# A change to a kernel

A Trainium2 kernel in raw Bass. Each change is traced through the code before it is run; then its result is given, and at the end why.

## The inputs

From the reference program:

~~~python
kernel_name = 'mk_gnn_preln_d1_gnn_r8_a946c1'
~~~

The reference program's inputs, by name, type and shape:

~~~text
x: float32 [12500, 256]
src: int32 [212500]
dst: int32 [212500]
L0_gnn_g0: float32 [256]
L0_gnn_b0: float32 [256]
L0_gnn_W1a: float32 [256, 256]
L0_gnn_b1a: float32 [256]
L0_gnn_g1: float32 [256]
L0_gnn_bt1: float32 [256]
L0_gnn_W1b: float32 [256, 256]
L0_gnn_b1b: float32 [256]
L0_gnn_W2a: float32 [256, 256]
L0_gnn_b2a: float32 [256]
L0_gnn_g2: float32 [256]
L0_gnn_bt2: float32 [256]
L0_gnn_W2b: float32 [256, 256]
L0_gnn_b2b: float32 [256]
~~~

## The kernel

This version passes the check below. Parts that the changes do not touch are left out, as marked.

~~~python
import math
from contextlib import ExitStack
import concourse.bass as bass
from concourse import mybir
P = 128
N = 12500
D = 256
E = 212500
KC = D // P
LN_EPS = 1e-5
BN_EPS = 1e-5
NB = (N + P - 1) // P
NPAD = NB * P
LAST = N - (NB - 1) * P
CH = 7
NCH = NB // CH
LB = NCH // 2
NPAIR = NB // 2
PB = 4
G = 8
GE = G * P
NG = (E + GE - 1) // GE
TAIL = E - (NG - 1) * GE
R = 4
RW = 272
DP = 260
NALL = NG * NB
NC_G = (NG + P - 1) // P
FAR = 1.0e6
PLAIN = 24
FIRST = PLAIN * GE
STEP = 64
STRIDE = GE + STEP
REACH = 95
WIN = STRIDE + 2 * REACH
SHIFTS = 8
NGR = 197
NODES_PER_GROUP = GE * N / E
FIRST_NODE = FIRST * N / E
NODE_TOL = 32
BASE_MAX = float(N - 100)
LEAST = [max(STEP * (g - PLAIN) + FIRST_NODE - NODE_TOL - REACH, g * NODES_PER_GROUP - P) for g in range(NGR)]
MOST = [LEAST[g] + 2 * NODE_TOL + 2 ** SHIFTS for g in range(NGR)]
BLOCK_END = [max(g for g in range(NGR) if LEAST[g] < P * (b + 1)) for b in range(NB)]
BLOCKS_AFTER = [[b for b in range(NB) if BLOCK_END[b] == g] for g in range(NGR)]
BLOCKS_REACHED = [min(NB, int(MOST[g] // P) + 2) for g in range(NGR)]
SLOT = [g % R if g < NGR else R - 2 + (g - NGR) % 2 for g in range(NG)]
SLOT_BEFORE = [max([h for h in range(g) if SLOT[h] == SLOT[g]], default=None) for g in range(NG)]
QUADS = NGR // R
PREP_GROUPS = [(max(PLAIN, c * P), min(NGR, (c + 1) * P)) for c in range(NC_G)]
PREP_STAGES = SHIFTS + 8
PREP_AT = [{i + 2: i for i in range(PREP_STAGES)}, {2 * i + 40: i for i in range(PREP_STAGES)}]
assert NB % (2 * CH) == 0 and TAIL < GE and NG < NC_G * P
assert E - N + FIRST_NODE + NODE_TOL <= NGR * GE and STEP + 2 * REACH < 2 ** SHIFTS
assert len(BLOCKS_AFTER[NGR - 1]) == 2 and max(len(x) for x in BLOCKS_AFTER[:NGR - 1]) == 1
assert max(PREP_AT[0]) < PLAIN - R and max(PREP_AT[1]) < P - R
F32 = mybir.dt.float32
I32 = mybir.dt.int32
ALU = mybir.AluOpType
ACT = mybir.ActivationFunctionType
def build(nc, x, src, dst, g0, b0, W1a, b1a, g1, bt1, W1b, b1b, W2a, b2a, g2, bt2, W2b, b2b, out):
    tables = [nc.dram_tensor(f"node_rows_{i}", (NPAD, D), F32, kind="Internal").ap() for i in range(2)]
    layers = [(W1a, b1a, g1, bt1, W1b, b1b), (W2a, b2a, g2, bt2, W2b, b2b)]
    ctx = ExitStack()
    with ctx:
        def sb(name, shape, dt=F32):
            return ctx.enter_context(nc.sbuf_tensor(name, shape, dt))
        def pb(name, shape):
            return ctx.enter_context(nc.psum_tensor(name, shape, F32))
        def sem(name):
            return ctx.enter_context(nc.semaphore(name))
        acc = sb("acc", [P, (NB + 1) * DP])
        rows = sb("rows", [P, R * G * RW])
        def ring_rows(i, width):
            at = i * NC_G * (GE + 1)
            return rows[:, at:at + NC_G * width].rearrange("p (c e) -> p c e", e=width)
        dst_full = ring_rows(0, GE + 1)
        dst_given = dst_full[:, :, 0:GE]
        node_steps, src_rows, src_above = [ring_rows(i, GE) for i in range(1, 4)]
        edge_ints = sb("edge_ints", [P, NC_G * GE], I32)
# ... lines 81 to 85 left out
        work = sb("work", [P, 2 * NC_G * GE])
        dst_rows = work[:, 0:NC_G * GE].rearrange("p (c e) -> p c e", e=GE)
        edge_tmp = work[:, NC_G * GE:2 * NC_G * GE].rearrange("p (c e) -> p c e", e=GE)
        feat_major = work[:, 4 * D:(4 + CH) * D].rearrange("p (u k f) -> p u k f", k=KC, f=P)
        pre_relu = work[:, (4 + CH) * D:(6 + CH) * D].rearrange("p (u f) -> p u f", f=D)
        WIN_DST, WIN_TMP = 6 * D, 6 * D + WIN + 1
        work_ints = work[:, :].bitcast(I32)
        sp_rows = work[:, 0:2 * DP].rearrange("p (u w) -> p u w", w=DP)
        sp_src = edge_ints[:, NG * G:NG * G + NC_G * P].rearrange("p (c e) -> p c e", e=P)
        win_dst = work_ints[:, WIN_DST:WIN_DST + WIN + 1]
        win_tmp = work_ints[:, WIN_TMP:WIN_TMP + WIN]
        win_src = window_ints[:, 0:WIN]
        group_dst = work[:, WIN_DST:WIN_DST + GE]
        group_tmp = work[:, WIN_TMP:WIN_TMP + GE]
        group_src = window_ints[:, :].bitcast(F32)[:, 0:GE]
# ... lines 101 to 136 left out
        ln_mv = sb("ln_mv", [P, LB, CH, 2])
        ln_var = sb("ln_var", [P, LB, CH])
        ln_root = sb("ln_root", [P, LB, CH])
        ln_half = sb("ln_half", [P, CH])
        ln_scale = sb("ln_scale", [P, LB, CH])
        ln_bias = sb("ln_bias", [P, LB, CH])
        bn_stats = sb("bn_stats", [P, KC, NB * 6])
        bn_mv = sb("bn_mv", [P, KC, 2])
        bn_rstd = sb("bn_rstd", [P, KC])
        bn_scale = sb("bn_scale", [P, KC])
        bn_shift = sb("bn_shift", [P, KC])
        bn_var = sb("bn_var", [P, KC])
        bn_root = sb("bn_root", [P, KC])
# ... lines 150 to 172 left out
        bn_rooted = sem("bn_rooted")
        ln_ready = sem("ln_ready")
        h_ready = sem("h_ready")
        table_stored = sem("table_stored")
        src_transposed = sem("src_transposed")
        src_ready = sem("src_ready")
        sp_landed = sem("sp_landed")
        rest_marked = sem("rest_marked")
        src_plain = sem("src_plain")
        windows_loaded = sem("windows_loaded")
        windows_free = sem("windows_free")
        prep_step = sem("prep_step")
        prep_ready = sem("prep_ready")
# ... lines 186 to 197 left out
        sum_transposed = sem("sum_transposed")
        sum_taken = sem("sum_taken")
        z_done = sem("z_done")
        z_kept = sem("z_kept")
        z_measured = sem("z_measured")
        bn_step = sem("bn_step")
        bn_inverted = sem("bn_inverted")
        bn_fold = sem("bn_fold")
        act_ready = sem("act_ready")
        y_done = sem("y_done")
        y_biased = sem("y_biased")
        y_out = sem("y_out")
        x_again = [sem(f"x_again{i}") for i in range(2)]
        out_stored = sem("out_stored")
        def block_of(b):
            return acc[:, bass.ds(b * DP, D)]
        def half_block(b, k):
            return acc[:, bass.ds(b * DP + k * P, P)]
        def chunk_of(c):
            return acc[:, c * (CH * DP):(c + 1) * (CH * DP)].rearrange("p (k f) -> p k f", f=DP)[:, :, 0:D]
        def dram_chunk(dram, c):
            return dram[c * (CH * P):(c + 1) * (CH * P), :].rearrange("(k p) f -> p k f", p=P)
        def short_chunk(dram, sbuf):
            first = (NCH - 1) * CH * P
            cut = first + (CH - 1) * P
            return ((dram[first:cut, :].rearrange("(k p) f -> p k f", p=P), sbuf[:, 0:CH - 1, :]),
                    (dram[cut:N, :], sbuf[0:LAST, CH - 1, :]))
        def x_slot(i):
            return rows[:, i * CH * D:(i + 1) * CH * D].rearrange("p (k f) -> p k f", f=D)
        def at(table, i):
            return table[0:1, bass.ds(i, 1)]
        def tile_of(slot, t, width):
            return rows[:, (slot * G + t) * RW:(slot * G + t) * RW + width]
        EDGE_PIECES = ((0, P), (P, 64), (P + 64, NG - 1 - P - 64), (NG - 1, 1))
        EDGE_DMAS = 2 * len(EDGE_PIECES) + 1 + 4
        LOW, REST, FULL = FIRST - REACH, P - PLAIN, NGR - 1 - P
        WINDOW_DMAS = (4, 4)
        CONST_DMAS = 6 + 8
        BN = 4
        POOL_LOADED = 4
        POOL_SETUP = 7
        SETUP_CHECKED = 19
        SETUP_LANES = SETUP_CHECKED + 3 + NC_G
        SETUP_FOLDED = SETUP_LANES + 5 + NC_G + 2
        PREP_ROUNDS = 5
        def landed(layer, g):
            before = layer * SLOT.count(SLOT[g]) + SLOT[0:g].count(SLOT[g])
            return (before + 1) * 16
        def edge_rows(of, at, step, n, width):
            return bass.AP(of.tensor, of.offset + at, [[step, n], [1, width]])
        block = ctx.enter_context(nc.Block())
        @block.sync
        def _(sp):
            for c in range(LB):
                sp.dma_start(chunk_of(c), dram_chunk(x, c)).then_inc(x_loaded[c], 16)
            sp.wait_ge(pool_consts, 1)
            for of, to, width in ((dst, dst_int, GE + 1), (src, src_int, GE)):
# ... lines 255 to 258 left out
            for c in range(LB - 1):
                sp.wait_ge(x_loaded[c], 16)
                sp.dma_start(chunk_of(LB + c), dram_chunk(x, LB + c)).then_inc(x_loaded[c], 16)
            sp.wait_ge(x_loaded[LB - 1], 16)
            for dram, sbuf in short_chunk(x, chunk_of(NCH - 1)):
                sp.dma_start(sbuf, dram).then_inc(x_loaded[LB - 1], 16)
            def store_rows(t, c, done, count):
                sp.wait_ge(done, count)
                sp.dma_start(dram_chunk(tables[t], c), chunk_of(c)).then_inc(table_stored, 16)
            for c in range(NCH):
                store_rows(0, c, h_ready, c + 1)
            for i, (wa, _, _, _, wb, bb) in enumerate(layers):
                sp.dma_start(w_a[i][:, :, :], wa.rearrange("(k p) f -> p k f", p=P)).then_inc(consts_loaded, 16)
                sp.dma_start(w_b[i][:, :, :], wb.rearrange("(k p) f -> p k f", p=P)).then_inc(consts_loaded, 16)
                sp.dma_start(bias_b[i][:, :], bb.partition_broadcast(P)).then_inc(consts_loaded, 16)
            for i, v in enumerate((g0, b0, b1a, g1, bt1, b2a, g2, bt2)):
# ... lines 275 to 277 left out
            for of, to, width in ((dst, win_dst, WIN + 1), (src, win_src, WIN)):
                sp.dma_start(to[0:PLAIN, 0:width], edge_rows(of, 0, STRIDE, PLAIN, width)).then_inc(windows_loaded, 16)
                sp.dma_start(to[PLAIN:P, 0:width], edge_rows(of, LOW, STRIDE, REST, width)).then_inc(windows_loaded, 16)
            sp.wait_ge(windows_free, 1)
            for of, to, width in ((dst, win_dst, WIN + 1), (src, win_src, WIN)):
                at_row = LOW + REST * STRIDE
                sp.dma_start(to[0:FULL, 0:width], edge_rows(of, at_row, STRIDE, FULL, width)).then_inc(windows_loaded, 16)
                at_row += FULL * STRIDE
                sp.dma_start(to[FULL:FULL + 1, 0:E - at_row], edge_rows(of, at_row, STRIDE, 1, E - at_row)
                             ).then_inc(windows_loaded, 16)
            sp.wait_ge(src_plain, 1)
            sp.wait_ge(table_stored, 16 * NCH)
            _, found = nc.values_load_multi_w_load_instructions(sp_src[40:41, 0, 0:32], engines=(mybir.EngineType.SP,), min_val=0, max_val=N - 1)
            for i, v in enumerate(found):
                sp.dma_start(sp_rows[i:i + 1, 0, 0:D], tables[0][bass.ds(v, 1), :]).then_inc(sp_landed, 16)
            sp.wait_ge(sp_landed, 16 * 32)
            for c in range(NCH):
                store_rows(1, c, y_out, (c + 1) * CH)
            sp.wait_ge(groups_done, NG + NGR)
            def load_again(c):
                sp.dma_start(x_slot(c % 2), dram_chunk(x, c)).then_inc(x_again[c % 2], 16)
            load_again(0)
            load_again(1)
            for c in range(NCH):
                sp.wait_ge(y_out, NB + (c + 1) * CH)
                if c < NCH - 1:
                    sp.dma_start(dram_chunk(out, c), chunk_of(c)).then_inc(out_stored, 16)
                if c < NCH - 3:
                    load_again(c + 2)
                if c == NCH - 3:
                    for dram, sbuf in short_chunk(x, x_slot(1)):
                        sp.dma_start(sbuf, dram).then_inc(x_again[1], 16)
            for dram, sbuf in short_chunk(out, chunk_of(NCH - 1)):
                sp.dma_start(dram, sbuf).then_inc(out_stored, 16)
            sp.wait_ge(out_stored, 16 * (NCH + 1))
        @block.gpsimd
        def _(pool):
            pool.memset(dst_int[:, NC_G - 1, :], N)
            pool.memset(src_int[:, NC_G - 1, :], 0)
            pool.memset(window_ends[:, :, :], N)
            pool.memset(block_of(NB), 0.0)
# ... lines 319 to 324 left out
            pool.memset(ones[:, :], 1.0)
            pool.memset(acc[:, :].rearrange("p (b f) -> p b f", f=DP)[:, :, D:D + 1], 1.0).then_inc(pool_consts, 1)
            done = 0
            def setup(ins):
                nonlocal done
                ins.then_inc(pool_setup, 1)
                done += 1
# ... lines 332 to 338 left out
            pool.wait_ge(pool_setup, done)
            setup(pool.tensor_tensor(node_steps, dst_given, dst_full[:, :, 1:GE + 1], ALU.subtract))
            setup(pool.tensor_tensor(src_above, src_rows, dst_given, ALU.subtract))
            pool.wait_ge(pool_setup, done)
            setup(pool.tensor_tensor(dst_rows, node_steps, node_steps, ALU.mult))
            assert done == POOL_SETUP
            pool.tensor_copy(sp_src, src_rows[:, :, (G - 1) * P:G * P])
            pool.wait_ge(setup_done, SETUP_FOLDED - 2)
            pool.wait_ge(src_ready, 1)
            pool.memset(rows[:, :].rearrange("p (t w) -> p t w", w=RW)[:, :, D:D + 1], 1.0).then_inc(pool_consts, 1)
            pool.wait_ge(pool_consts, 3)
            def gather(layer):
                pool.wait_ge(table_stored, 16 * NCH * (layer + 1))
                for g in range(NG):
                    slot, before = SLOT[g], SLOT_BEFORE[g]
                    if layer == 0 and g in (PLAIN, P):
                        pool.wait_ge(src_plain, 1 if g == PLAIN else 2)
                    if layer == 0 and g == NGR:
                        pool.wait_ge(rest_marked, 1)
                    if before is not None:
                        pool.wait_ge(groups_done, layer * NG + before + 1)
                    for j in range(G):
                        if before is not None and before >= NGR:
                            pool.wait_ge(tile_landed[slot][j], landed(layer, before))
                        elif before is None and layer and slot >= R - 2:
                            pool.wait_ge(tile_landed[slot][j], landed(0, max(h for h in range(NG) if SLOT[h] == slot)))
                        limits = dict(bounds_check=NPAD - 1, oob_is_err=False) if g >= NGR else {}
                        pool.indirect_dma_start(
                            tile_of(slot, j, D), None, tables[layer][:, :],
                            bass.IndirectOffsetOnAxis(src_all[:, g * G + j:g * G + j + 1], 0), **limits
                        ).then_inc(tile_landed[slot][j], 16)
            gather(0)
            gather(1)
            for slot in range(R - 2, R):
                for j in range(G):
                    pool.wait_ge(tile_landed[slot][j], landed(1, max(h for h in range(NG) if SLOT[h] == slot)))
        @block.tensor
        def _(pe):
            pe.sem_inc(y_done, CH)
            pe.sem_inc(sum_transposed, 2)
            pe.wait_ge(pool_setup, POOL_LOADED)
            def tiles_to_columns(rows_of):
                for c in range(NC_G):
                    for j in range(G):
                        bank = pair_ps[c * (G // 4) + j // 4]
                        mm = pe.transpose(bank[:, (j % 4) * P:(j % 4 + 1) * P], rows_of[:, c, j * P:(j + 1) * P], ident[:, :])
                return mm
            tiles_to_columns(src_rows).then_inc(src_transposed, 1)
            pe.wait_ge(setup_done, SETUP_CHECKED)
            pe.matmul(agg_ps[1][:, 0:8], ones[:, :], checks[:, :], start=True, stop=True).then_inc(setup_products, 1)
# ... lines 389 to 400 left out
            def transpose_pair(q):
                pe.wait_ge(h_ready, (2 * q + 1) // CH + 1)
                if q >= PB:
                    pe.wait_ge(pair_measured, q - PB + 1)
                for u in range(2):
                    for k in range(KC):
                        at_col = (k * 2 + u) * P
                        mm = pe.transpose(pair_ps[q % PB][:, at_col:at_col + P], half_block(2 * q + u, k), ident[:, :])
                mm.then_inc(transposed, 1)
            def shift_product():
                pe.wait_ge(bn_step, BN)
                for k in range(KC):
                    mm = pe.matmul(set_ps[0:1, 0:D], bn_shift[:, k:k + 1], w_a[0][:, k, :], start=(k == 0), stop=(k == KC - 1))
                mm.then_inc(setup_products, 1)
            def walk(layer):
                width = D + 1 if layer == 0 else D
                def sum_group(g):
                    pe.wait_ge(onehot_ready, layer * NGR + g + 1)
                    for t in range(G):
                        pe.wait_ge(tile_landed[g % R][t], landed(layer, g))
                        mm = pe.matmul(agg_ps[g % 2][:, 0:width], onehot[:, g % 2, t, :], tile_of(g % R, t, width),
                                       start=(t == 0), stop=(t == G - 1))
                    mm.then_inc(groups_done, 1)
                def prep_product(c, i):
                    pe.wait_ge(prep_ready, c * (PREP_ROUNDS + 1) + i + 1)
                    if i == 0:
                        pe.matmul(set_ps[:, 0:P], ones[:, :], diag[:, 0, c, :], start=True, stop=False, skip_group_check=True)
                        mm = pe.matmul(set_ps[0:1, P:2 * P], first_block[:, c:c + 1], ident[:, :], start=False, stop=True,
                                       skip_group_check=True)
                    else:
                        of = group_dst if i < 3 else group_src
                        for j in range(4):
                            first = ((i - 1) % 2 * 4 + j) * P
                            mm = pe.transpose(set_ps[:, j * P:(j + 1) * P], of[:, first:first + P], ident[:, :])
                    mm.then_inc(prep_products, 1)
                def transpose_sum(b, par):
                    pe.wait_ge(sum_taken, b + (layer * NB + 1))
                    for k in range(KC):
                        mm = pe.transpose(tr_ps[par][:, k * P:(k + 1) * P], half_block(b, k), ident[:, :])
                    if layer == 0:
                        mm = pe.matmul(tr_ps[par][0:1, D:D + P], acc[:, b * DP + D:b * DP + D + 1], ident[:, :],
                                       start=True, stop=True)
                    mm.then_inc(sum_transposed, 1)
                def first_product(b, par):
                    pe.wait_ge(sum_taken, b + (layer * NB + 3))
                    pe.wait_ge(z_kept, b + (layer * NB + 1))
                    if layer == 0:
                        pe.wait_ge(setup_done, SETUP_FOLDED + 1)
                    for o in range(KC):
                        to, last = mm_ps[par][:, o * P:(o + 1) * P], o == KC - 1
                        for k in range(KC):
                            mm = pe.matmul(to, w_a[layer][:, k, o * P:(o + 1) * P], feat_major[:, par, k, :],
                                           start=(o == 0 and k == 0), stop=(last and k == KC - 1 and layer == 1),
                                           skip_group_check=True)
                        if layer == 0:
                            mm = pe.matmul(to, shift_row[0:1, o * P:(o + 1) * P], degree_row[0:1, par, :], start=False,
                                           stop=last, skip_group_check=True)
                    mm.then_inc(z_done, 1)
                def sum_complete(b):
                    pe.wait_ge(sums_added, 2 * (layer * NGR + BLOCK_END[b] + 1))
                with pe.If(pe.value_load(is_general[0:1, 0:1], min_val=0, max_val=1) == 0):
                    for g in range(NGR + 2):
                        if g < NGR:
                            sum_group(g)
                        for c in range(NC_G if layer == 0 else 0):
                            i = PREP_AT[c].get(g, 0) - (PREP_STAGES - PREP_ROUNDS)
                            if i >= 0:
                                prep_product(c, i)
                        for b in BLOCKS_AFTER[g - 2] if g >= 2 else []:
                            first_product(b, b % 2)
                        for b in BLOCKS_AFTER[g - 1] if 1 <= g <= NGR else []:
                            sum_complete(b)
                            transpose_sum(b, b % 2)
                    pe.sem_inc(groups_done, NG - NGR)
                with pe.If(pe.value_load(is_general[0:1, 0:1], min_val=0, max_val=1) == 1):
                    def sum_pair(n, slot, j, count):
                        pe.wait_ge(pairs_added, n + 1)
                        pe.wait_ge(pairs_placed, n + 1)
                        for t in range(G):
                            pe.wait_ge(tile_landed[slot][t], count)
                            mm = pe.matmul(agg_ps[j][:, 0:width], onehot[:, j, t, :], tile_of(slot, t, width),
                                           start=(t == 0), stop=(t == G - 1))
                        mm.then_inc(pairs_done, 1)
# ... lines 484 to 501 left out
            def second_product(layer):
                for b in range(NB):
                    m = layer * NB + b
                    pe.wait_ge(act_ready, m + 1)
                    pe.wait_ge(y_biased, m + 1)
                    for k in range(KC):
                        mm = pe.matmul(mm_ps[b % 2][:, 0:D], feat_major[:, b % CH, k, :], w_b[layer][:, k, :],
                                       start=(k == 0), stop=(k == KC - 1))
                    mm.then_inc(y_done, 1)
# ... lines 511 to 519 left out
        def _(act):
            act.wait_ge(pool_consts, 1)
            act.dma_start(first_node[:, :], dst[FIRST:FIRST + 1].partition_broadcast(P)).then_inc(edges_loaded, 16)
            def ends_of(at, step, n, apart, count):
                return bass.AP(dst.tensor, dst.offset + at, [[step, n], [apart, count]])
            at_row = LOW + REST * STRIDE
            for to, of in ((window_ends[0:PLAIN, 0, :], ends_of(0, GE, PLAIN, GE - 1, 2)),
                           (window_ends[PLAIN:P, 0, :], ends_of(LOW, STRIDE, REST, WIN - 1, 2)),
                           (window_ends[0:FULL, 1, :], ends_of(at_row, STRIDE, FULL, WIN - 1, 2)),
                           (window_ends[FULL:FULL + 1, 1, 0:1], ends_of(at_row + FULL * STRIDE, STRIDE, 1, 1, 1))):
                act.dma_start(to, of, allow_slow_non_contiguous=True).then_inc(edges_loaded, 16)
            act.sem_inc(z_kept, 2)
            act.sem_inc(sum_taken, 2)
            def ln_root_of(i, k):
                act.wait_ge(ln_measured, i * LB + (k + 1))
                act.activation(ln_root[:, k, :], ln_var[:, k, :], ACT.Sqrt).then_inc(ln_rooted, 1)
            def normalize(i, k):
                act.wait_ge(ln_ready, i * LB + (k + 1))
                for u in range(CH):
                    b = i * (LB * CH) + (k * CH + u)
                    ins = act.activation(block_of(b), block_of(b), ACT.Relu,
                                         bias=ln_bias[:, k, u:u + 1], scale=ln_scale[:, k, u:u + 1])
                ins.then_inc(h_ready, 1)
            for i in range(2):
# ... lines 544 to 547 left out
                normalize(i, LB - 1)
            def bn_root_of(which):
                act.wait_ge(bn_step, which * BN + 2)
                act.activation(bn_root[:, :], bn_var[:, :], ACT.Sqrt).then_inc(bn_rooted, 1)
            act.wait_ge(src_transposed, 1)
            for c in range(NC_G):
                n = min(P, NG - c * P)
# ... lines 555 to 558 left out
            ins.then_inc(src_ready, 1)
            act.wait_ge(consts_loaded, 16 * CONST_DMAS)
            bn_root_of(0)
            def add_self(layer):
                width = D + 1 if layer == 0 else D
                act.wait_ge(self_ready, 2)
                act.wait_ge(table_stored, 16 * NCH * (layer + 1))
                for b in range(NB):
                    if layer == 0:
                        act.wait_ge(transposed, b // 2 + 1)
                    to = acc[:, b * DP:b * DP + width]
                    act.activation(to, to, ACT.Identity, scale=self_scale[:, b:b + 1]).then_inc(self_added, 1)
            def dense(layer):
                bias_a = vec[:, 2 + 3 * layer, :]
                add_self(layer)
                def take_sum(b):
                    act.wait_ge(sum_transposed, layer * NB + b + 3)
                    if layer == 0 and b == 0:
                        act.wait_ge(bn_step, BN)
                    if layer == 0:
                        act.copy(degree_row[0:1, b % 2, :], tr_ps[b % 2][0:1, D:D + P])
                        for k in range(KC):
                            ins = act.activation(feat_major[:, b % 2, k, :], tr_ps[b % 2][:, k * P:(k + 1) * P], ACT.Identity,
                                                 scale=bn_scale[:, k:k + 1])
                    else:
                        ins = act.copy(feat_major[:, b % 2, :, :].rearrange("p k f -> p (k f)"), tr_ps[b % 2][:, 0:D])
                    ins.then_inc(sum_taken, 1)
                def keep_z(b):
                    act.wait_ge(z_done, layer * NB + b + 1)
                    for k in range(KC):
                        ins = act.activation(half_block(b, k), mm_ps[b % 2][:, k * P:(k + 1) * P], ACT.Identity,
                                             bias=bias_a[:, k:k + 1])
                    ins.then_inc(z_kept, 1)
                for b in range(NB):
                    take_sum(b)
                    keep_z(b)
                bn_root_of(layer + 1)
                act.wait_ge(bn_step, (2 + layer) * BN)
                for b in range(NB):
                    act.wait_ge(y_done, layer * NB + b + 1)
                    for k in range(KC):
                        ins = act.activation(feat_major[:, b % CH, k, :], half_block(b, k), ACT.Relu,
                                             bias=bn_shift[:, k:k + 1], scale=bn_scale[:, k:k + 1])
                    ins.then_inc(act_ready, 1)
# ... lines 603 to 605 left out
        def _(dve):
            dve.sem_inc(pairs_added, 2)
            dve.sem_inc(y_biased, 2)
            def inverse_root(stage, r, half, var, root, before, done):
                if stage == 0:
                    dve.reciprocal(r, root).then_inc(newton_step, 1)
                if stage == 1:
                    dve.wait_ge(newton_step, before + 1)
                    dve.scalar_tensor_tensor(half, var, -0.5, r, ALU.mult, ALU.mult).then_inc(newton_step, 1)
                if stage == 2:
                    dve.wait_ge(newton_step, before + 2)
                    dve.tensor_tensor(half, half, r, ALU.mult).then_inc(newton_step, 1)
                if stage == 3:
                    dve.wait_ge(newton_step, before + 3)
                    dve.scalar_tensor_tensor(r, half, 1.5, r, ALU.add, ALU.mult).then_inc(done, 1)
            def ln_measure(i, k):
                dve.wait_ge(x_loaded[k], i * (32 if k == LB - 1 else 16) + 16)
                for u in range(CH):
                    ins = dve.bn_stats(ln_stats[:, u, :], block_of(i * (LB * CH) + (k * CH + u)))
# ... lines 625 to 633 left out
            def ln_finish(i, k, stage):
                if stage == 0:
                    dve.wait_ge(ln_rooted, i * LB + (k + 1))
                if stage < 4:
                    inverse_root(stage, ln_scale[:, k, :], ln_half[:, :], ln_var[:, k, :], ln_root[:, k, :],
                                 i * (3 * LB) + 3 * k, ln_scaled)
                if stage == 4:
                    dve.wait_ge(ln_scaled, i * LB + (k + 1))
                    dve.scalar_tensor_tensor(ln_bias[:, k, :], ln_mv[:, k, :, 0], -1.0, ln_scale[:, k, :],
                                             ALU.mult, ALU.mult).then_inc(ln_ready, 1)
# ... lines 644 to 649 left out
            def setup(ins):
                nonlocal done
                ins.then_inc(setup_done, 1)
                done += 1
# ... lines 654 to 708 left out
            dve.wait_ge(self_ready, 1)
            dve.tensor_scalar(self_scale[:, :], self_tmp[:, :], regular[:, 0:1], 1.0, ALU.mult, ALU.add).then_inc(self_ready, 1)
            dve.wait_ge(setup_products, 3)
            dve.tensor_scalar(in_second[:, :], agg_ps[0][:, 0:NG], part_col[:, 0:1], None, ALU.is_gt)
# ... lines 713 to 718 left out
                for h in range(G // 4):
                    of = pair_ps[c * (G // 4) + h][:, :].rearrange("p (j g) -> p j g", g=P)
                    ins = dve.tensor_copy(to[:, h * 4:h * 4 + 4, :], of[:, :, 0:n])
            ins.then_inc(walk_ready, 1)
            def measure(half, b):
                for k in range(KC):
                    ins = dve.bn_stats(bn_stats[:, k, bass.ds(b * 6, 6)], half(k))
                return ins
            def measure_pair(q):
                dve.wait_ge(transposed, q + 1)
                width = 2 * P if q < NPAIR - 1 else P + LAST
                measure(lambda k: pair_ps[q % PB][:, k * 2 * P:k * 2 * P + width], q).then_inc(pair_measured, 1)
            def scale_and_shift(which, gamma, beta):
                for k in range(KC):
                    ins = dve.bn_aggr(bn_mv[:, k, :], bn_stats[:, k, 0:(NB if which else NPAIR) * 6])
                ins.then_inc(bn_step, 1)
                base = which * BN
                dve.wait_ge(bn_step, base + 1)
                dve.tensor_scalar(bn_var[:, :], bn_mv[:, :, 1], BN_EPS, None, ALU.add).then_inc(bn_step, 1)
                dve.wait_ge(bn_rooted, which + 1)
                for stage in range(4):
                    inverse_root(stage, bn_rstd[:, :], bn_half[:, :], bn_var[:, :], bn_root[:, :], 3 * (NCH + which),
                                 bn_inverted)
                dve.wait_ge(bn_inverted, which + 1)
                dve.tensor_tensor(bn_scale[:, :], bn_rstd[:, :], gamma, ALU.mult).then_inc(bn_step, 1)
                dve.wait_ge(bn_step, base + 3)
                dve.scalar_tensor_tensor(bn_shift[:, :], bn_mv[:, :, 0], -1.0, bn_scale[:, :], ALU.mult, ALU.mult
                                         ).then_inc(bn_fold, 1)
                dve.wait_ge(bn_fold, which + 1)
                dve.tensor_tensor(bn_shift[:, :], bn_shift[:, :], beta, ALU.add).then_inc(bn_step, 1)
                dve.wait_ge(bn_step, base + 4)
            def shift_of_h():
                dve.wait_ge(consts_loaded, 16 * CONST_DMAS)
                dve.wait_ge(pair_measured, NPAIR)
                scale_and_shift(0, vec[:, 0, :], vec[:, 1, :])
                dve.wait_ge(setup_products, 5)
                dve.tensor_copy(shift_row[:, :], set_ps[0:1, 0:D]).then_inc(setup_done, 1)
            def place(layer, g):
                dve.tensor_tensor(onehot[:, g % 2, :, :],
                                  dst_all[:, g * G:(g + 1) * G].unsqueeze(2).to_broadcast([P, G, P]),
                                  lane_ps[:, 0:P].unsqueeze(1).to_broadcast([P, G, P]),
                                  ALU.is_equal).then_inc(onehot_ready, 1)
            steps = 0
            def prep(c, stage):
                lo, hi = PREP_GROUPS[c]
                lanes = slice(lo - c * P, hi - c * P)
                def step(ins):
                    nonlocal steps
                    ins.then_inc(prep_step, 1)
                    steps += 1
                def after():
                    dve.wait_ge(prep_step, steps)
                def tiles_from_columns(to, h):
                    of = set_ps[:, :].rearrange("p (j g) -> p j g", g=P)[:, :, lanes]
                    return dve.tensor_copy(to[:, lo * G:hi * G].rearrange("p (g j) -> p j g", j=G)[:, h * 4:h * 4 + 4, :], of)
# ... lines 774 to 838 left out
            def mark_rest():
                rest = src_all[:, NGR * G:NG * G]
                dve.wait_ge(src_ready, 1)
                dve.tensor_scalar(rest, rest, beyond[:, 0:1], None, ALU.add).then_inc(rest_marked, 1)
            def begin_walk(layer):
                with dve.If(dve.value_load(is_general[0:1, 0:1], min_val=0, max_val=1) == 0):
                    place(layer, 0)
                    place(layer, 1)
            def walk(layer):
                width = D + 1 if layer == 0 else D
                def add_group(g):
                    col = dve.value_load(at(group_col, g), min_val=0, max_val=(NB - 1) * DP)
                    dve.wait_ge(groups_done, layer * NG + g + 1)
                    dve.wait_ge(sums_added, 2 * (layer * NGR + g))
                    dve.wait_ge(self_added, layer * NB + BLOCKS_REACHED[g])
                    for of, lanes in ((col, in_first), (col + DP, in_second)):
                        to = acc[:, bass.ds(of, width)]
                        dve.scalar_tensor_tensor(to, agg_ps[g % 2][:, 0:width], lanes[:, g:g + 1], to,
                                                 ALU.mult, ALU.add).then_inc(sums_added, 1)
                def measure_kept(b):
                    dve.wait_ge(z_kept, b + (layer * NB + 3))
                    return measure(lambda k: half_block(b, k), b)
                with dve.If(dve.value_load(is_general[0:1, 0:1], min_val=0, max_val=1) == 0):
                    for g in range(NGR + 4):
                        if g < NGR:
                            add_group(g)
                            if g + 2 < NGR:
                                place(layer, g + 2)
                            for c in range(NC_G if layer == 0 else 0):
                                if g in PREP_AT[c]:
                                    prep(c, PREP_AT[c][g])
                        for b in BLOCKS_AFTER[g - 4] if g >= 4 else []:
                            if b < NB - 1:
                                measure_kept(b)
                with dve.If(dve.value_load(is_general[0:1, 0:1], min_val=0, max_val=1) == 1):
                    dve.wait_ge(self_added, (layer + 1) * NB)
                    if layer == 0:
                        dve.wait_ge(windows_loaded, 16 * WINDOW_DMAS[0])
                        dve.sem_inc(windows_free, 1)
                        dve.sem_inc(src_plain, NC_G)
                        dve.wait_ge(windows_loaded, 16 * sum(WINDOW_DMAS))
                    with dve.Fori(0, NG) as g:
                        with dve.Fori(0, NB // 2) as i:
                            for j in range(2):
                                dve.scalar_tensor_tensor(
                                    onehot[:, j, :, :],
                                    dst_all[:, bass.ds(g * G, G)].unsqueeze(2).to_broadcast([P, G, P]),
                                    block_start[:, bass.ds(i * 2 + j, 1)],
                                    iota_row[:, :].unsqueeze(1).to_broadcast([P, G, P]),
                                    ALU.subtract, ALU.is_equal).then_inc(pairs_placed, 1)
                            for j in range(2):
                                n = g * NB + i * 2 + (layer * NALL + j)
                                dve.wait_ge(pairs_done, n + 1)
                                dve.wait_ge(pairs_added, n + 2)
                                to = acc[:, bass.ds((i * 2 + j) * DP, width)]
                                dve.tensor_tensor(to, to, agg_ps[j][:, 0:width], ALU.add).then_inc(pairs_added, 1)
                    dve.wait_ge(pairs_added, (layer + 1) * NALL + 2)
                    with dve.Fori(0, NB - 1) as b:
                        measure_kept(b)
                dve.wait_ge(z_kept, (layer + 1) * NB + 2)
                measure(lambda k: half_block(NB - 1, k)[:, 0:LAST], NB - 1).then_inc(z_measured, 1)
            def dense(layer):
                dve.wait_ge(z_measured, layer + 1)
                scale_and_shift(layer + 1, vec[:, 3 + 3 * layer, :], vec[:, 4 + 3 * layer, :])
                for b in range(NB):
                    par, c, u = b % 2, b // CH, b % CH
                    if layer == 1 and u == 0:
                        dve.wait_ge(x_again[c % 2], 16 * (c // 2 + 1 + (c == NCH - 1)))
                    dve.wait_ge(y_done, layer * NB + b + 1 + CH)
                    dve.tensor_tensor(pre_relu[:, par, :], mm_ps[par][:, 0:D], bias_b[layer][:, :], ALU.add
                                      ).then_inc(y_biased, 1)
                    dve.wait_ge(y_biased, layer * NB + b + 3)
                    if layer == 0:
                        dve.tensor_scalar(block_of(b), pre_relu[:, par, :], 0.0, None, ALU.max).then_inc(y_out, 1)
                    else:
                        dve.scalar_tensor_tensor(block_of(b), pre_relu[:, par, :], 0.0, x_slot(c % 2)[:, u, :],
                                                 ALU.max, ALU.add).then_inc(y_out, 1)
            dve.wait_ge(walk_ready, 1)
            begin_walk(0)
# ... lines 918 to 926 left out
_INS = ["x", "src", "dst"] + [f"L0_gnn_{n}" for n in
                              ("g0", "b0", "W1a", "b1a", "g1", "bt1", "W1b", "b1b", "W2a", "b2a", "g2", "bt2", "W2b", "b2b")]
def kernel(**inputs):
# ... lines 930 to 934 left out
    for name in _INS:
        a = np.ascontiguousarray(inputs[name])
        arrays[f"in_{name}"] = a
        aps.append(nc.dram_tensor(f"in_{name}", a.shape, mybir.dt.from_np(a.dtype), kind="ExternalInput").ap())
    out = nc.dram_tensor("out_0", (N, D), F32, kind="ExternalOutput").ap()
# ... lines 940 to 943 left out
~~~

## The check

Each version is built for the chip and then run in the instruction-level simulator with its race detector on. The run must end, and the outputs must be finite and agree with the reference within bounds. A version can fail by a data race, a semaphore race, a deadlock, NaN or inf, wrong values, a read of memory that it has not written, or a refusal by the build. The simulator fills memory that was never written with NaN and refuses most reads of bytes that still belong to an earlier tile. The race detector takes semaphore waits and drains, with what follows from them, as order. Queue order serves between TensorE's matmuls and transposes, except in the row-tile case below; on another engine it does not order a compute instruction's write after an earlier compute instruction's read, whatever the distance. It also counts as data races, when nothing orders them, two engines on one PSUM bank and 32-partition quadrant, reads included; two matmuls from different row tiles of one tiling mode into one bank and quadrant; and two Pool instructions in which different Q7 cores both read or both write the same 16 partitions, the cores being counted from each operand's start partition. A wait on an engine's compute instruction covers its earlier compute instructions. Most reads of SBUF or PSUM bytes last written under another tensor's name are refused, padding included.

## Change 1, to the kernel above

~~~diff
--- before.py
+++ after.py
@@ -50,9 +50,11 @@
 PREP_GROUPS = [(max(PLAIN, c * P), min(NGR, (c + 1) * P)) for c in range(NC_G)]
 PREP_STAGES = SHIFTS + 8
 PREP_AT = [{i + 2: i for i in range(PREP_STAGES)}, {2 * i + 40: i for i in range(PREP_STAGES)}]
+BN_EARLY = NB - 4
+LAST_PIECES = [(0, 3), (3, 5), (5, 6), (6, 7)]
 assert NB % (2 * CH) == 0 and TAIL < GE and NG < NC_G * P
 assert E - N + FIRST_NODE + NODE_TOL <= NGR * GE and STEP + 2 * REACH < 2 ** SHIFTS
-assert len(BLOCKS_AFTER[NGR - 1]) == 2 and max(len(x) for x in BLOCKS_AFTER[:NGR - 1]) == 1
+assert BLOCK_END[BN_EARLY - 1] + 4 < NGR and len(BLOCKS_AFTER[NGR - 1]) == 2 and max(len(x) for x in BLOCKS_AFTER[:NGR - 1]) == 1
 assert max(PREP_AT[0]) < PLAIN - R and max(PREP_AT[1]) < P - R
 F32 = mybir.dt.float32
 I32 = mybir.dt.int32
@@ -90,8 +92,6 @@
         pre_relu = work[:, (4 + CH) * D:(6 + CH) * D].rearrange("p (u f) -> p u f", f=D)
         WIN_DST, WIN_TMP = 6 * D, 6 * D + WIN + 1
         work_ints = work[:, :].bitcast(I32)
-        sp_rows = work[:, 0:2 * DP].rearrange("p (u w) -> p u w", w=DP)
-        sp_src = edge_ints[:, NG * G:NG * G + NC_G * P].rearrange("p (c e) -> p c e", e=P)
         win_dst = work_ints[:, WIN_DST:WIN_DST + WIN + 1]
         win_tmp = work_ints[:, WIN_TMP:WIN_TMP + WIN]
         win_src = window_ints[:, 0:WIN]
@@ -140,7 +140,7 @@
         ln_half = sb("ln_half", [P, CH])
         ln_scale = sb("ln_scale", [P, LB, CH])
         ln_bias = sb("ln_bias", [P, LB, CH])
-        bn_stats = sb("bn_stats", [P, KC, NB * 6])
+        bn_stats = sb("bn_stats", [P, KC, 3 + NB * 6])
         bn_mv = sb("bn_mv", [P, KC, 2])
         bn_rstd = sb("bn_rstd", [P, KC])
         bn_scale = sb("bn_scale", [P, KC])
@@ -176,7 +176,6 @@
         table_stored = sem("table_stored")
         src_transposed = sem("src_transposed")
         src_ready = sem("src_ready")
-        sp_landed = sem("sp_landed")
         rest_marked = sem("rest_marked")
         src_plain = sem("src_plain")
         windows_loaded = sem("windows_loaded")
@@ -201,6 +200,7 @@
         z_kept = sem("z_kept")
         z_measured = sem("z_measured")
         bn_step = sem("bn_step")
+        bn_early = sem("bn_early")
         bn_inverted = sem("bn_inverted")
         bn_fold = sem("bn_fold")
         act_ready = sem("act_ready")
@@ -233,6 +233,7 @@
         LOW, REST, FULL = FIRST - REACH, P - PLAIN, NGR - 1 - P
         WINDOW_DMAS = (4, 4)
         CONST_DMAS = 6 + 8
+        TABLE_DMAS = [16 * NCH, 16 * (2 * NCH - 1 + len(LAST_PIECES))]
         BN = 4
         POOL_LOADED = 4
         POOL_SETUP = 7
@@ -265,6 +266,15 @@
             def store_rows(t, c, done, count):
                 sp.wait_ge(done, count)
                 sp.dma_start(dram_chunk(tables[t], c), chunk_of(c)).then_inc(table_stored, 16)
+            def store_last(dram, stored, first):
+                for at_block, end in LAST_PIECES:
+                    sp.wait_ge(y_out, first + (NCH - 1) * CH + end)
+                    rows_of = dram[((NCH - 1) * CH + at_block) * P:min(dram.shape[0], ((NCH - 1) * CH + end) * P), :]
+                    if rows_of.shape[0] % P:
+                        to, of = rows_of, chunk_of(NCH - 1)[0:LAST, at_block, :]
+                    else:
+                        to, of = rows_of.rearrange("(k p) f -> p k f", p=P), chunk_of(NCH - 1)[:, at_block:end, :]
+                    sp.dma_start(to, of).then_inc(stored, 16)
             for c in range(NCH):
                 store_rows(0, c, h_ready, c + 1)
             for i, (wa, _, _, _, wb, bb) in enumerate(layers):
@@ -285,31 +295,24 @@
                 at_row += FULL * STRIDE
                 sp.dma_start(to[FULL:FULL + 1, 0:E - at_row], edge_rows(of, at_row, STRIDE, 1, E - at_row)
                              ).then_inc(windows_loaded, 16)
-            sp.wait_ge(src_plain, 1)
-            sp.wait_ge(table_stored, 16 * NCH)
-            _, found = nc.values_load_multi_w_load_instructions(sp_src[40:41, 0, 0:32], engines=(mybir.EngineType.SP,), min_val=0, max_val=N - 1)
-            for i, v in enumerate(found):
-                sp.dma_start(sp_rows[i:i + 1, 0, 0:D], tables[0][bass.ds(v, 1), :]).then_inc(sp_landed, 16)
-            sp.wait_ge(sp_landed, 16 * 32)
-            for c in range(NCH):
+            for c in range(NCH - 1):
                 store_rows(1, c, y_out, (c + 1) * CH)
+            store_last(tables[1], table_stored, 0)
             sp.wait_ge(groups_done, NG + NGR)
             def load_again(c):
                 sp.dma_start(x_slot(c % 2), dram_chunk(x, c)).then_inc(x_again[c % 2], 16)
             load_again(0)
             load_again(1)
-            for c in range(NCH):
+            for c in range(NCH - 1):
                 sp.wait_ge(y_out, NB + (c + 1) * CH)
-                if c < NCH - 1:
-                    sp.dma_start(dram_chunk(out, c), chunk_of(c)).then_inc(out_stored, 16)
+                sp.dma_start(dram_chunk(out, c), chunk_of(c)).then_inc(out_stored, 16)
                 if c < NCH - 3:
                     load_again(c + 2)
                 if c == NCH - 3:
                     for dram, sbuf in short_chunk(x, x_slot(1)):
                         sp.dma_start(sbuf, dram).then_inc(x_again[1], 16)
-            for dram, sbuf in short_chunk(out, chunk_of(NCH - 1)):
-                sp.dma_start(dram, sbuf).then_inc(out_stored, 16)
-            sp.wait_ge(out_stored, 16 * (NCH + 1))
+            store_last(out, out_stored, NB)
+            sp.wait_ge(out_stored, 16 * (NCH - 1 + len(LAST_PIECES)))
         @block.gpsimd
         def _(pool):
             pool.memset(dst_int[:, NC_G - 1, :], N)
@@ -342,13 +345,12 @@
             pool.wait_ge(pool_setup, done)
             setup(pool.tensor_tensor(dst_rows, node_steps, node_steps, ALU.mult))
             assert done == POOL_SETUP
-            pool.tensor_copy(sp_src, src_rows[:, :, (G - 1) * P:G * P])
             pool.wait_ge(setup_done, SETUP_FOLDED - 2)
             pool.wait_ge(src_ready, 1)
             pool.memset(rows[:, :].rearrange("p (t w) -> p t w", w=RW)[:, :, D:D + 1], 1.0).then_inc(pool_consts, 1)
             pool.wait_ge(pool_consts, 3)
             def gather(layer):
-                pool.wait_ge(table_stored, 16 * NCH * (layer + 1))
+                pool.wait_ge(table_stored, TABLE_DMAS[layer])
                 for g in range(NG):
                     slot, before = SLOT[g], SLOT_BEFORE[g]
                     if layer == 0 and g in (PLAIN, P):
@@ -414,9 +416,11 @@
                 mm.then_inc(setup_products, 1)
             def walk(layer):
                 width = D + 1 if layer == 0 else D
-                def sum_group(g):
+                def sum_group(g, beside=()):
                     pe.wait_ge(onehot_ready, layer * NGR + g + 1)
                     for t in range(G):
+                        if t in beside:
+                            beside[t]()
                         pe.wait_ge(tile_landed[g % R][t], landed(layer, g))
                         mm = pe.matmul(agg_ps[g % 2][:, 0:width], onehot[:, g % 2, t, :], tile_of(g % R, t, width),
                                        start=(t == 0), stop=(t == G - 1))
@@ -459,18 +463,31 @@
                 def sum_complete(b):
                     pe.wait_ge(sums_added, 2 * (layer * NGR + BLOCK_END[b] + 1))
                 with pe.If(pe.value_load(is_general[0:1, 0:1], min_val=0, max_val=1) == 0):
-                    for g in range(NGR + 2):
-                        if g < NGR:
+                    def complete(b):
+                        sum_complete(b)
+                        transpose_sum(b, b % 2)
+                    def first_products(g):
+                        for b in BLOCKS_AFTER[g]:
+                            first_product(b, b % 2)
+                    def completes(g):
+                        for b in BLOCKS_AFTER[g]:
+                            complete(b)
+                    for g in range(NGR):
+                        if g < NGR - 1:
                             sum_group(g)
+                        else:
+                            sum_group(g, {1: lambda: completes(NGR - 2), 2: lambda: first_products(NGR - 3),
+                                          4: lambda: first_products(NGR - 2)})
                         for c in range(NC_G if layer == 0 else 0):
                             i = PREP_AT[c].get(g, 0) - (PREP_STAGES - PREP_ROUNDS)
                             if i >= 0:
                                 prep_product(c, i)
-                        for b in BLOCKS_AFTER[g - 2] if g >= 2 else []:
-                            first_product(b, b % 2)
-                        for b in BLOCKS_AFTER[g - 1] if 1 <= g <= NGR else []:
-                            sum_complete(b)
-                            transpose_sum(b, b % 2)
+                        if 2 <= g < NGR - 1:
+                            first_products(g - 2)
+                        if 1 <= g < NGR - 1:
+                            completes(g - 1)
+                    completes(NGR - 1)
+                    first_products(NGR - 1)
                     pe.sem_inc(groups_done, NG - NGR)
                 with pe.If(pe.value_load(is_general[0:1, 0:1], min_val=0, max_val=1) == 1):
                     def sum_pair(n, slot, j, count):
@@ -562,7 +579,7 @@
             def add_self(layer):
                 width = D + 1 if layer == 0 else D
                 act.wait_ge(self_ready, 2)
-                act.wait_ge(table_stored, 16 * NCH * (layer + 1))
+                act.wait_ge(table_stored, TABLE_DMAS[layer])
                 for b in range(NB):
                     if layer == 0:
                         act.wait_ge(transposed, b // 2 + 1)
@@ -589,8 +606,12 @@
                         ins = act.activation(half_block(b, k), mm_ps[b % 2][:, k * P:(k + 1) * P], ACT.Identity,
                                              bias=bias_a[:, k:k + 1])
                     ins.then_inc(z_kept, 1)
-                for b in range(NB):
+                for b in range(NB - 2):
                     take_sum(b)
+                    keep_z(b)
+                for b in range(NB - 2, NB):
+                    take_sum(b)
+                for b in range(NB - 2, NB):
                     keep_z(b)
                 bn_root_of(layer + 1)
                 act.wait_ge(bn_step, (2 + layer) * BN)
@@ -722,15 +743,20 @@
             ins.then_inc(walk_ready, 1)
             def measure(half, b):
                 for k in range(KC):
-                    ins = dve.bn_stats(bn_stats[:, k, bass.ds(b * 6, 6)], half(k))
+                    ins = dve.bn_stats(bn_stats[:, k, bass.ds(b * 6 + 3, 6)], half(k))
                 return ins
+            def place_of(b):
+                return (b - BN_EARLY) % NB
             def measure_pair(q):
                 dve.wait_ge(transposed, q + 1)
                 width = 2 * P if q < NPAIR - 1 else P + LAST
                 measure(lambda k: pair_ps[q % PB][:, k * 2 * P:k * 2 * P + width], q).then_inc(pair_measured, 1)
             def scale_and_shift(which, gamma, beta):
+                if which:
+                    dve.wait_ge(bn_early, 4 * which)
                 for k in range(KC):
-                    ins = dve.bn_aggr(bn_mv[:, k, :], bn_stats[:, k, 0:(NB if which else NPAIR) * 6])
+                    of = bn_stats[:, k, 0:3 + (NB - BN_EARLY) * 6] if which else bn_stats[:, k, 3:3 + NPAIR * 6]
+                    ins = dve.bn_aggr(bn_mv[:, k, :], of)
                 ins.then_inc(bn_step, 1)
                 base = which * BN
                 dve.wait_ge(bn_step, base + 1)
@@ -855,9 +881,18 @@
                         to = acc[:, bass.ds(of, width)]
                         dve.scalar_tensor_tensor(to, agg_ps[g % 2][:, 0:width], lanes[:, g:g + 1], to,
                                                  ALU.mult, ALU.add).then_inc(sums_added, 1)
-                def measure_kept(b):
+                def measure_kept(b, at_place):
                     dve.wait_ge(z_kept, b + (layer * NB + 3))
-                    return measure(lambda k: half_block(b, k), b)
+                    return measure(lambda k: half_block(b, k), at_place)
+                def sum_early():
+                    count = float(BN_EARLY * P)
+                    dve.wait_ge(bn_early, 4 * layer + 1)
+                    dve.memset(bn_stats[:, :, 0:1], count).then_inc(bn_early, 1)
+                    for k in range(KC):
+                        ins = dve.bn_aggr(bn_stats[:, k, 1:3], bn_stats[:, k, 3 + (NB - BN_EARLY) * 6:3 + NB * 6])
+                    ins.then_inc(bn_early, 1)
+                    dve.wait_ge(bn_early, 4 * layer + 3)
+                    dve.tensor_scalar(bn_stats[:, :, 2], bn_stats[:, :, 2], count, None, ALU.mult).then_inc(bn_early, 1)
                 with dve.If(dve.value_load(is_general[0:1, 0:1], min_val=0, max_val=1) == 0):
                     for g in range(NGR + 4):
                         if g < NGR:
@@ -868,8 +903,12 @@
                                 if g in PREP_AT[c]:
                                     prep(c, PREP_AT[c][g])
                         for b in BLOCKS_AFTER[g - 4] if g >= 4 else []:
-                            if b < NB - 1:
-                                measure_kept(b)
+                            if b == BN_EARLY - 1:
+                                measure_kept(b, place_of(b)).then_inc(bn_early, 1)
+                            elif b < NB - 1:
+                                measure_kept(b, place_of(b))
+                        if g == NGR - 1:
+                            sum_early()
                 with dve.If(dve.value_load(is_general[0:1, 0:1], min_val=0, max_val=1) == 1):
                     dve.wait_ge(self_added, (layer + 1) * NB)
                     if layer == 0:
@@ -893,10 +932,14 @@
                                 to = acc[:, bass.ds((i * 2 + j) * DP, width)]
                                 dve.tensor_tensor(to, to, agg_ps[j][:, 0:width], ALU.add).then_inc(pairs_added, 1)
                     dve.wait_ge(pairs_added, (layer + 1) * NALL + 2)
-                    with dve.Fori(0, NB - 1) as b:
-                        measure_kept(b)
+                    with dve.Fori(0, BN_EARLY - 1) as b:
+                        measure_kept(b, b + (NB - BN_EARLY))
+                    measure_kept(BN_EARLY - 1, place_of(BN_EARLY - 1)).then_inc(bn_early, 1)
+                    sum_early()
+                    for b in range(BN_EARLY, NB - 1):
+                        measure_kept(b, place_of(b))
                 dve.wait_ge(z_kept, (layer + 1) * NB + 2)
-                measure(lambda k: half_block(NB - 1, k)[:, 0:LAST], NB - 1).then_inc(z_measured, 1)
+                measure(lambda k: half_block(NB - 1, k)[:, 0:LAST], place_of(NB - 1)).then_inc(z_measured, 1)
             def dense(layer):
                 dve.wait_ge(z_measured, layer + 1)
                 scale_and_shift(layer + 1, vec[:, 3 + 3 * layer, :], vec[:, 4 + 3 * layer, :])
~~~

### Trace

1. Hunks in order.
- Constants: BN_EARLY = 94, LAST_PIECES, a longer assert.
- sp_rows and sp_src (views of work and edge_ints) and sp_landed go; bn_early arrives.
- bn_stats grows by 3 floats per k; its slots start at column 3.
- TABLE_DMAS replaces 16·NCH·(layer+1) in Pool and ScalarE waits on table_stored.
- SP: the indexed-row block goes; the last chunk of tables[1] and out is stored in four pieces.
- Pool: one tensor_copy goes.
- PE: the last walk group (196) interleaves block work on tr_ps and mm_ps between its agg_ps matmuls.
- ScalarE: take_sum and keep_z are reordered for blocks 96 and 97.
- DVE: place_of rotates the slots; sum_early condenses 94 blocks into one triple; bn_aggr reads 27 columns.

2. Python-time facts. NB = 98, LAST = 84, NCH = 14, NGR = 197. LEAST[g] is governed by 64(g−24)+1318.65 near the end. Block 93 needs LEAST < 12032, so g ≤ 191 and BLOCK_END[93] = 191; 191+4 = 195 < 197 holds. Block 94 ends at 193, block 95 at 195, blocks 96 and 97 at 196; groups 192 and 194 close nothing. The assert therefore passes.

3. Does the PE loop still emit each block once? For g ≤ 195, `first_products(g - 2)` reaches group 193 (block 94) and `completes(g - 1)` reaches group 194, with block 94 completed at g = 194. At g = 196, t = 1 completes block 95, t = 2 does group 194 (empty), and t = 4 does first_product(95). Then `completes(NGR - 1)` and `first_products(NGR - 1)` do 96 and 97. Each appears once, each transpose before its product.

4. Can group 196 deadlock, since DVE's add_group(196) waits for groups_done and PE waits inside that group? For layer 0, sum_complete(95) needs sums_added ≥ 392, given by add_group(195), which needs only group 195. transpose_sum(95) needs sum_taken ≥ 96, from take_sum(93). first_product(95) needs sum_taken ≥ 98 (take_sum(95)) and z_kept ≥ 96 (keep_z(93)). take_sum(95) follows keep_z(94), whose product PE issued at g = 195. DVE's place(196) ran at g = 194, before add_group(195). None of these needs group 196, so the chain moves.

5. The ScalarE reorder: take 96, take 97, keep 96, keep 97. PE transposes 96 (sum_taken ≥ 97) and 97 (≥ 98), both met by take_sum(95). first_product(96) wants sum_taken ≥ 99 and z_kept ≥ 97; first_product(97) wants 100 and 98, where 98 is keep_z(95), issued before take_sum(96). No cycle.
Does take_sum(97) overwrite feat_major or degree_row parity 1 while first_product(95) reads it? keep_z(95) waited for z_done ≥ 96, which is that product's increment. take_sum(96) is covered likewise by keep_z(94).
The general-branch PE loop is partly left out. With sequential or pipelined calls of these helpers the same counts suffice.

6. Do the interleaved matmuls disturb the open agg_ps[0] group? The Trainium skill's PSUM page states that a first matmul clears bits only in its own 2 KiB bank and written quadrants. The tr_ps and mm_ps definitions are left out. They are separate names from agg_ps, and agg_ps is being accumulated by PE or read by DVE while tr_ps is used throughout the walk. A shared bank would make DVE's read of agg_ps[1] meet a PE write there in the ordinary trips. Parity separation also holds: first_product(97) runs beside keep_z(96), on mm_ps[1] against mm_ps[0]. Nothing printed puts two of these in one bank.

7. Slots of bn_stats. place_of(94..97) = 0..3; place_of(0) = 4; place_of(93) = 97. Early data is columns 3+24 = 27 to 591, exactly 94 slots. The final bn_aggr reads 0:27: one triple (count, mean, count·variance) plus four six-wide slots. sum_early writes column 0 by memset, columns 1:3 by bn_aggr, and column 2 times 12032. Is a triple in the right form? Each bn_stats result is two triples in six columns, and a mean and variance turned into count, mean and count·variance is consistent with that. The skill does not say the field order or whether 27 columns are accepted; 27 is a whole number of triples. This is a residual risk.

8. Order on DVE for those bytes. bn_early in layer 0: measure of block 93 → 1, memset → 2, bn_aggr → 3, tensor_scalar → 4. The wait for 1 orders all early slots before bn_aggr; the wait for 3 orders the aggregate before the in-place multiply; `dve.wait_ge(bn_early, 4 * which)` with which = 1 waits for 4. In layer 1 the values are 5, 7 and 8. All increments are DVE's in order, and each wait needs the latest one issued.
Late slots 0..3 are covered by z_measured, on block 97's measurement. Write-after-read across layers: the final bn_aggr increments bn_step and `dve.wait_ge(bn_step, base + 1)` follows; the pair aggregate, now 3:297, closes the same way before any walk measurement.

9. Is every early block measured by g = 196? Block 93 is measured at g = 195 (BLOCKS_AFTER[191]) with the increment, then sum_early runs at g = 196. Later trips: block 94 at 197, 95 at 199, 96 at 200, and 97 by the final measure. The general branch runs Fori 0..92, then 93, sum_early, then 94..96: same slots, same count.

10. Table stores. Layer 0: 14 DMAs, 224. Layer 1: 13+4 = 17, total 31·16 = 496, and TABLE_DMAS[1] = 16·(28−1+4) = 496. The pieces wait y_out ≥ 94, 96, 97, 98, exactly the blocks they read; DVE writes only later blocks meanwhile. The removed SP wait for 224 raises a question: may a layer-1 store feed the layer-0 wait? Each needs y_out, which follows add_self(0) and the gathers, both behind the 224 wait. Closed.

11. Output stores. The last piece is rows 12416 to 12500, 84 rows, so the remainder branch takes chunk[0:84, 6, :]. The others are whole blocks. out_stored ends at 16·17, matching `NCH - 1 + len(LAST_PIECES)`. x_slot reloading keeps its conditions for c = 0..12.

12. Removed SP and Pool code. sp_rows and sp_src have no remaining printed reader; the Pool copy carried no increment, and its neighbours keep their setup_done and src_ready waits. groups_done: `pe.sem_inc` still comes after waits on sums_added that follow group 196, so the SP wait for NG+NGR keeps its meaning. SBUF grows by 24 bytes.

13. Weighing. No race, cycle or count error stands. The riskiest new access is the 27-column bn_aggr over the hand-made triple, ordered by the wait for bn_early at 4·which; its format is a part that the printed lines leave unproved. The forecast is that the version passes.

Verdict before the run: it passes the check (chance of passing: 88 in 100).

### Result

The version passed the check. It also gave the right result on a Trainium2 chip.

## Why change 1 passed

A near version failed with a data race:

~~~text
RaceCondition: Single-core race (core 0)
READ(bn_stats) without proper synchronization with prior op WRITE(bn_stats) which is DVE instruction #1319, but this READ is only synchronized with DVE instructions through #1318.
Prior Instruction I-33248 : DVE BNStats wait:S[z_kept]>=96 out=[dt.float32@bn_stats_set+585:[[1182, 128], [1, 6]]] in=[dt.float32@acc_set+24180:[[25740, 128], [1, 128]]] 
Current Instruction I-33275 : DVE BNStatsAggregate out=[dt.float32@bn_stats_set+1:[[1182, 128], [1, 2]]] in=[dt.float32@bn_stats_set+27:[[1182, 128], [1, 564]]] 
~~~

From that version to this one:

~~~diff
--- before.py
+++ after.py
@@ -754,5 +754,5 @@
             def scale_and_shift(which, gamma, beta):
                 if which:
-                    dve.wait_ge(bn_early, 3 * which)
+                    dve.wait_ge(bn_early, 4 * which)
                 for k in range(KC):
                     of = bn_stats[:, k, 0:3 + (NB - BN_EARLY) * 6] if which else bn_stats[:, k, 3:3 + NPAIR * 6]
@@ -887,9 +887,10 @@
                 def sum_early():
                     count = float(BN_EARLY * P)
+                    dve.wait_ge(bn_early, 4 * layer + 1)
                     dve.memset(bn_stats[:, :, 0:1], count).then_inc(bn_early, 1)
                     for k in range(KC):
                         ins = dve.bn_aggr(bn_stats[:, k, 1:3], bn_stats[:, k, 3 + (NB - BN_EARLY) * 6:3 + NB * 6])
                     ins.then_inc(bn_early, 1)
-                    dve.wait_ge(bn_early, 3 * layer + 2)
+                    dve.wait_ge(bn_early, 4 * layer + 3)
                     dve.tensor_scalar(bn_stats[:, :, 2], bn_stats[:, :, 2], count, None, ALU.mult).then_inc(bn_early, 1)
                 with dve.If(dve.value_load(is_general[0:1, 0:1], min_val=0, max_val=1) == 0):
@@ -903,5 +904,7 @@
                                     prep(c, PREP_AT[c][g])
                         for b in BLOCKS_AFTER[g - 4] if g >= 4 else []:
-                            if b < NB - 1:
+                            if b == BN_EARLY - 1:
+                                measure_kept(b, place_of(b)).then_inc(bn_early, 1)
+                            elif b < NB - 1:
                                 measure_kept(b, place_of(b))
                         if g == NGR - 1:
@@ -930,6 +933,7 @@
                                 dve.tensor_tensor(to, to, agg_ps[j][:, 0:width], ALU.add).then_inc(pairs_added, 1)
                     dve.wait_ge(pairs_added, (layer + 1) * NALL + 2)
-                    with dve.Fori(0, BN_EARLY) as b:
+                    with dve.Fori(0, BN_EARLY - 1) as b:
                         measure_kept(b, b + (NB - BN_EARLY))
+                    measure_kept(BN_EARLY - 1, place_of(BN_EARLY - 1)).then_inc(bn_early, 1)
                     sum_early()
                     for b in range(BN_EARLY, NB - 1):
~~~

The easiest place to break was `sum_early`. Its `dve.bn_aggr` reads columns 27 to 591 of `bn_stats`, the 94 slots that DVE `bn_stats` instructions wrote shortly before. Writer and reader share one engine, and the Trainium skill's VectorE page states that the DRAIN does not make a same-engine read-after-write safe. Here the race detector takes only semaphore waits and drains as order, so a wait or an explicit drain must order them.

This version increments `bn_early` on block 93's measurement and has `dve.wait_ge(bn_early, 4 * layer + 1)` ahead of the aggregate. Block 93 is the last early block, and a wait on an engine's compute instruction covers its earlier compute instructions.

The near version had neither. The message names the pair: a BNStats write at column 585 = 3 + 97·6, waiting for z_kept >= 96 = 93 + 3, so block 93, k = 0; and the BNStatsAggregate reading 564 columns from 27, which covers 585. The read was synchronized only through #1318, and the write is #1319. The loop hunk adds the increment, the `sum_early` hunk adds the wait. The added increment per layer turns the later thresholds from `3 * layer + 2` and `3 * which` into `4 * layer + 3` and `4 * which`. The `Fori` hunk does the same for the general branch; no failure there is shown.

The trace in hindsight. The forecast was right. Step 8 decided it: it counted `bn_early` as 1, 2, 3, 4 in layer 0 and 5, 7, 8 for the layer 1 waits, and tied the wait for 1 to all early slots, exactly the edge that the near version lacks. The passing run settles step 7's doubt in the simulator: the hand-made triple with 27 columns is accepted and gives right values there, and the chip run also gave the right result. Step 6 rested on left-out PSUM definitions and step 5's general branch on left-out lines.

To carry over. When a change adds a VectorE instruction that reads what recent VectorE instructions wrote, check for a semaphore increment on the last such writer or on a later VectorE compute instruction and a wait on it before the read, or for a drain between them, and recount every later threshold on that semaphore.
